# Splitting the early layernorm tiles and the last w1 quantisation piece between engines, with statistics, w1 maxima, w1 loads and warm-up matmuls rescheduled

A Trainium2 kernel in raw Bass, reviewed for correctness before it was run.

## The reference

~~~python
import numpy as np
import jax
import jax.numpy as jnp
def _softmax(x, axis=-1):
    return jax.nn.softmax(x, axis=axis)
def _gelu(x):
    return jax.nn.gelu(x, approximate=True)
def _silu(x):
    return jax.nn.silu(x)
def _sigmoid(x):
    return jax.nn.sigmoid(x)
def _layernorm(x, axis=-1, eps=1e-05):
    m = jnp.mean(x, axis=axis, keepdims=True)
    v = jnp.var(x, axis=axis, keepdims=True)
    return (x - m) / jnp.sqrt(v + eps)
def _scatter_add(tgt, idx, src, axis=0):
    return tgt.at[idx].add(src)
def _segment_sum(src, seg, n):
    return jax.ops.segment_sum(src, seg, n)
kernel_name = 'mk_flamingo_gated_d1_seqx_r2_5f55a1'
def setup_inputs(seed: int=0):
    np.random.seed(seed)
    _w = jnp.asarray
    def _rec_inputs():
        import jax
        import jax.numpy as jnp
        _rk = jax.random.key(seed)
        x = -0.000125 + 0.9999 * jax.random.normal(jax.random.fold_in(_rk, 1), (8, 512, 512), jnp.float32)
        _lenS = 512 - jax.random.randint(jax.random.fold_in(_rk, 7), (8,), 0, max(1, 512 // 4) + 1, jnp.int32)
        _lenS2 = 512 - jax.random.randint(jax.random.fold_in(_rk, 8), (8,), 0, max(1, 512 // 4) + 1, jnp.int32)
        _ctx_1024P = jax.random.normal(jax.random.fold_in(_rk, 11), (8, 16, 512), jnp.float32)
        _ctx_1024c = jax.random.dirichlet(jax.random.fold_in(_rk, 511), 0.3 * jnp.ones((16,), jnp.float32), (8, 512))
        _ctx_1024t = jnp.einsum('bsk,bkd->bsd', _ctx_1024c, _ctx_1024P)
        _ctx_1024t = _ctx_1024t * jax.lax.rsqrt(jnp.mean(jnp.square(_ctx_1024t)) + 1e-12) * 0.953939
        ctx_1024 = -1.52775e-05 + 0.999936 * (_ctx_1024t + 0.3 * jax.random.normal(jax.random.fold_in(_rk, 611), (8, 512, 512), jnp.float32))
        _g = jax.random.normal(jax.random.fold_in(_rk, 9001), (2, 1), jnp.float32)
        _g = jnp.sign(_g) * jnp.maximum(jnp.abs(_g), 1.0) + (_g == 0) * 1.0
        g_xattn = _g[0]
        g_ffn = _g[1]
        return (x, ctx_1024, g_xattn, g_ffn)
    x, ctx_1024, g_xattn, g_ffn = _rec_inputs()
    def _L0_xattn_setup():
        import jax, jax.numpy as jnp
        import numpy as np
        N_HEADS = 4
        IN_FEATURES = 512
        def _channel_attention(qm, km, vm, scale):
            b, n, c = qm.shape
            d = c // N_HEADS
            qh = qm.reshape(b, n, N_HEADS, d).transpose(0, 2, 3, 1)
            kh = km.reshape(b, n, N_HEADS, d).transpose(0, 2, 3, 1)
            vh = vm.reshape(b, n, N_HEADS, d).transpose(0, 2, 3, 1)
            scores = jnp.einsum('bhdn,bhen->bhde', qh, kh) * scale
            attn = jax.nn.softmax(scores, axis=-1)
            out = jnp.einsum('bhde,bhen->bhdn', attn, vh)
            return out.transpose(0, 3, 1, 2).reshape(b, n, c)
        key = jax.random.key(seed)
        ks = jax.random.split(key, 20)
        B, HW, C = (2, 8192, 512)
        inp = {'q': jax.random.normal(ks[0], (B, HW, C), dtype=jnp.float32), 'k': jax.random.normal(ks[1], (B, HW, C), dtype=jnp.float32), 'v': jax.random.normal(ks[2], (B, HW, C), dtype=jnp.float32)}
        names = ['wqg', 'bqg', 'wkg', 'bkg', 'wvg', 'bvg', 'wql', 'bql', 'wkl', 'bkl', 'wvl', 'bvl', 'wp', 'bp']
        for i, n in enumerate(names):
            inp[n] = jax.random.normal(ks[3 + i], (C,), dtype=jnp.float32)
        return inp
    _L0_xattn_all = _L0_xattn_setup()
    _L0_xattn_in = {k: v for k, v in _L0_xattn_all.items() if k in ('wqg', 'bqg', 'wkg', 'bkg', 'wvg', 'bvg', 'wql', 'bql', 'wkl', 'bkl', 'wvl', 'bvl', 'wp', 'bp')}
    del _L0_xattn_all
    def _L0_ffn_setup():
        import jax, jax.numpy as jnp
        import numpy as np
        QP = 127.0
        MIN_RANGE = 1e-06
        def _ste_round(x):
            return x + jax.lax.stop_gradient(jnp.round(x) - x)
        def _quant_per_tensor(x):
            scale = jnp.maximum(jnp.max(jnp.abs(x)), MIN_RANGE) / QP
            return (_ste_round(x / scale), scale)
        def _qlinear(x2d, w, b):
            xq, sx = _quant_per_tensor(x2d)
            wq, sw = _quant_per_tensor(w)
            out = jnp.matmul(xq, wq.T) + b[None, :]
            return out * (sw * sx)
        key = jax.random.key(seed)
        k = jax.random.split(key, 5)
        B, N, D, H = (8, 512, 512, 2048)
        return {'x': jax.random.normal(k[0], (B, N, D), dtype=jnp.float32), 'w1': jax.random.normal(k[1], (H, D), dtype=jnp.float32) * 0.02, 'b1': jax.random.normal(k[2], (H,), dtype=jnp.float32) * 0.02, 'w2': jax.random.normal(k[3], (D, H), dtype=jnp.float32) * 0.02, 'b2': jax.random.normal(k[4], (D,), dtype=jnp.float32) * 0.02}
    _L0_ffn_all = _L0_ffn_setup()
    _L0_ffn_in = {k: v for k, v in _L0_ffn_all.items() if k in ('w1', 'b1', 'w2', 'b2')}
    del _L0_ffn_all
    return {'x': x, 'ctx_1024': ctx_1024, 'g_xattn': g_xattn, 'g_ffn': g_ffn, 'L0_xattn_wqg': _L0_xattn_in['wqg'], 'L0_xattn_bqg': _L0_xattn_in['bqg'], 'L0_xattn_wkg': _L0_xattn_in['wkg'], 'L0_xattn_bkg': _L0_xattn_in['bkg'], 'L0_xattn_wvg': _L0_xattn_in['wvg'], 'L0_xattn_bvg': _L0_xattn_in['bvg'], 'L0_xattn_wql': _L0_xattn_in['wql'], 'L0_xattn_bql': _L0_xattn_in['bql'], 'L0_xattn_wkl': _L0_xattn_in['wkl'], 'L0_xattn_bkl': _L0_xattn_in['bkl'], 'L0_xattn_wvl': _L0_xattn_in['wvl'], 'L0_xattn_bvl': _L0_xattn_in['bvl'], 'L0_xattn_wp': _L0_xattn_in['wp'], 'L0_xattn_bp': _L0_xattn_in['bp'], 'L0_ffn_w1': _L0_ffn_in['w1'], 'L0_ffn_b1': _L0_ffn_in['b1'], 'L0_ffn_w2': _L0_ffn_in['w2'], 'L0_ffn_b2': _L0_ffn_in['b2']}
def reference(x, ctx_1024, g_xattn, g_ffn, L0_xattn_wqg, L0_xattn_bqg, L0_xattn_wkg, L0_xattn_bkg, L0_xattn_wvg, L0_xattn_bvg, L0_xattn_wql, L0_xattn_bql, L0_xattn_wkl, L0_xattn_bkl, L0_xattn_wvl, L0_xattn_bvl, L0_xattn_wp, L0_xattn_bp, L0_ffn_w1, L0_ffn_b1, L0_ffn_w2, L0_ffn_b2):
    import jax
    import jax.numpy as jnp
    def _L0_xattn_ref(q, k, v, wqg, bqg, wkg, bkg, wvg, bvg, wql, bql, wkl, bkl, wvl, bvl, wp, bp):
        import jax, jax.numpy as jnp
        import numpy as np
        N_HEADS = 4
        IN_FEATURES = 512
        def _channel_attention(qm, km, vm, scale):
            b, n, c = qm.shape
            d = c // N_HEADS
            qh = qm.reshape(b, n, N_HEADS, d).transpose(0, 2, 3, 1)
            kh = km.reshape(b, n, N_HEADS, d).transpose(0, 2, 3, 1)
            vh = vm.reshape(b, n, N_HEADS, d).transpose(0, 2, 3, 1)
            scores = jnp.einsum('bhdn,bhen->bhde', qh, kh) * scale
            attn = jax.nn.softmax(scores, axis=-1)
            out = jnp.einsum('bhde,bhen->bhdn', attn, vh)
            return out.transpose(0, 3, 1, 2).reshape(b, n, c)
        scale = IN_FEATURES ** (-0.5)
        att_global = _channel_attention(q * wqg + bqg, k * wkg + bkg, v * wvg + bvg, scale)
        att_local = _channel_attention(q * wql + bql, k * wkl + bkl, v * wvl + bvl, scale)
        att = att_global + att_local
        return 2.0 * att * wp + bp
    def _L0_ffn_ref(x, w1, b1, w2, b2):
        import jax, jax.numpy as jnp
        import numpy as np
        QP = 127.0
        MIN_RANGE = 1e-06
        def _ste_round(x):
            return x + jax.lax.stop_gradient(jnp.round(x) - x)
        def _quant_per_tensor(x):
            scale = jnp.maximum(jnp.max(jnp.abs(x)), MIN_RANGE) / QP
            return (_ste_round(x / scale), scale)
        def _qlinear(x2d, w, b):
            xq, sx = _quant_per_tensor(x2d)
            wq, sw = _quant_per_tensor(w)
            out = jnp.matmul(xq, wq.T) + b[None, :]
            return out * (sw * sx)
        B, N, D = x.shape
        h = _qlinear(x.reshape(-1, D), w1, b1)
        h = jax.nn.gelu(h, approximate=False)
        o = _qlinear(h, w2, b2)
        return o.reshape(B, N, -1)
    x = x + jnp.tanh(g_xattn[0]) * _L0_xattn_ref(_layernorm(x, axis=-1), ctx_1024, ctx_1024, L0_xattn_wqg, L0_xattn_bqg, L0_xattn_wkg, L0_xattn_bkg, L0_xattn_wvg, L0_xattn_bvg, L0_xattn_wql, L0_xattn_bql, L0_xattn_wkl, L0_xattn_bkl, L0_xattn_wvl, L0_xattn_bvl, L0_xattn_wp, L0_xattn_bp)
    x = x + jnp.tanh(g_ffn[0]) * _L0_ffn_ref(_layernorm(x, axis=-1), L0_ffn_w1, L0_ffn_b1, L0_ffn_w2, L0_ffn_b2)
    return x
_drawn_inputs = setup_inputs
def setup_inputs(seed=0):
    import zlib
    import numpy as np
    out = dict(_drawn_inputs(seed))
    spreads = {}
    factors = {}
    for name, (base, spread) in spreads.items():
        noise = np.random.default_rng([zlib.crc32(name.encode()), seed]).standard_normal(out[name].shape)
        drawn = base * np.exp(spread * noise) if base else spread * noise
        out[name] = jnp.asarray(drawn.astype(out[name].dtype))
    for name, factor in factors.items():
        out[name] = (out[name] * factor).astype(out[name].dtype)
    return out
~~~

## The kernel before

This version passed the check below.

Parts that the change does not touch are left out, as marked.

~~~python
from contextlib import ExitStack
import concourse.bass as bass
from concourse import mybir
P = 128
F32 = mybir.dt.float32
BF16 = mybir.dt.bfloat16
ALU = mybir.AluOpType
ACT = mybir.ActivationFunctionType
AX = mybir.AxisListType
EPS = 1e-5
QP = 127.0
MIN_RANGE = 1e-6
MAGIC = 12582912.0
def gated_xattn_ffn(nc, x, ctx, ctxT, gates, cols, turned, b2, rows, blocks, w1T, w2T, out):
    B, N, D = x.shape
    HID = w1T.shape[1]
    NH = D // P
    NT = N // P
    KH = HID // P
    T = B * NT
    SCALE = float(D) ** -0.5
    PIECES = 8
    PW = NH * HID // PIECES
    SLOTS = 3
    CH = 4
    CW = KH // CH * N
    SPILLED = B - SLOTS
    MAXIMA = B * CH - 2 + 2 * KH // CH
    HEAD = P + 1
# ... lines 30 to 35 left out
    spill = nc.dram_tensor("spilled_hidden", (SPILLED * CH, P, CW), F32, kind="Internal").ap()
    with ExitStack() as es:
        def sb(name, shape, dt):
            return es.enter_context(nc.sbuf_tensor(name, shape, dt))
        def sem(name):
            return es.enter_context(nc.semaphore(name))
        X = sb("X", [P, B, NT, D], F32)
# ... lines 43 to 53 left out
        nmean1 = sb("nmean1", [P, NT], F32)
        rstd1 = sb("rstd1", [P, NT], F32)
        nmr1 = sb("nmr1", [P, NT], F32)
        half = sb("half", [P, T], F32)
        acol = sb("acol", [P, 65], F32)
        wp2 = sb("wp2", [P, 2 * NH], F32)
        nb = sb("nb", [P, 2 * NH], F32)
        Z = sb("Z", [P, 2 * NH], F32)
# ... lines 62 to 71 left out
        sc = sb("sc", [P, 24], F32)
        (W1MAX, W1ALL, SW1, ISW1, W2MAX, W2ALL, SW2, ISW2, XMAX, XALL, XROOT, SX, ISX, S1,
         HMAX, HALL, SH, ISH, S2) = (sc[:, i:i + 1] for i in range(19))
        w1max, w2max4 = hmax[:, 0:4 * NH], hmax[:, 4 * NH:4 * NH + CH]
# ... lines 76 to 82 left out
        cT_sb = [cut(NT * D).rearrange("p (h i n) -> p h i n", h=NH, i=NT) for _ in range(2)]
        q_sb = [cut(NT * D).rearrange("p (i h d) -> p i h d", i=NT, h=NH) for _ in range(2)]
        sq_sb = cut(NT * D).rearrange("p (i d) -> p i d", i=NT)
        E_sb = cut(2 * D).rearrange("p (j e) -> p j e", e=P)
# ... lines 87 to 91 left out
        ones = cut(P)
        w_stage = flat[:, 2 * CH * CW:]
        w2f = w2q[:, :].bitcast(F32)
        Tn_sb = w2f[:, 0:1024].rearrange("p (j e) -> p j e", e=P)
# ... lines 96 to 104 left out
        b2t = mid[:, 0:512]
        hq = w1q[:, :].rearrange("p (c k n) -> p c k n", c=CH, n=N)
        WQ, BQ, WV, BV = \
            [[colv[:, (4 * g + c) * NH:(4 * g + c + 1) * NH] for g in range(2)] for c in range(4)]
        WP = colv[:, 8 * NH:9 * NH]
        B1 = colv[:, 9 * NH:9 * NH + KH]
        PS = es.enter_context(nc.psum_tensor("PS", [P, 8, 512], F32))
# ... lines 112 to 117 left out
        OUT_BANK = [0, 1, 6, 7]
        def spread(bank):
            return PS[:, bank, 0:P]
        H_BANK = [0, 1, 2, 3, 6, 7]
# ... lines 122 to 131 left out
        first_in = sem("first_in")
        w1_in = [sem(f"w1_in{k}") for k in range(NH)]
        w2_in = [sem(f"w2_in{n}") for n in range(2)]
        zeroed = sem("zeroed")
        ident_ready = sem("ident_ready")
        ones_ready = sem("ones_ready")
        consts = sem("consts")
        tanh_ready = sem("tanh_ready")
        setup = sem("setup")
        bn_done, aggr_done, ln_step, nmr_done = (sem(n) for n in ("bn_done", "aggr_done", "ln_step", "nmr_done"))
        q_done, ks_step, g_done, sk_done, rh_done = (sem(n) for n in
            ("q_done", "ks_step", "g_done", "sk_done", "rh_done"))
        kc_done, ya_done = sem("kc_done"), sem("ya_done")
        a_done, aT_done, L_done, r_done = (sem(n) for n in ("a_done", "aT_done", "L_done", "r_done"))
        gw_done, s_done, exp_done = (sem(n) for n in ("gw_done", "s_done", "exp_done"))
        rz_done, rw_done, en_done, t_done, tn_done, tl_done = (sem(n) for n in
            ("rz_done", "rw_done", "en_done", "t_done", "tn_done", "tl_done"))
        m_done, c_done, row_done = (sem(n) for n in ("m_done", "c_done", "row_done"))
        o_done, x2_done, nm_done, sq_done, mxd_done = (sem(n) for n in
            ("o_done", "x2_done", "nm_done", "sq_done", "mxd_done"))
        ve_done, last_ve, rstd_done = sem("ve_done"), sem("last_ve"), sem("rstd_done")
        w1_step, w1y_done, w1q_done = (sem(n) for n in ("w1_step", "w1y_done", "w1q_done"))
        w1_all, w2_all, x_all, h_all = (sem(n) for n in ("w1_all", "w2_all", "x_all", "h_all"))
        w2_step, w2y_done, w2q_done = (sem(n) for n in ("w2_step", "w2y_done", "w2q_done"))
        xs_step, xs_pow, scales = (sem(n) for n in ("xs_step", "xs_pow", "scales"))
# ... lines 157 to 176 left out
        def out_parts(p, i):
            return [(0, D // 2), (D // 2, D // 2)] if isinstance(p, int) and (p, i) == (B - 1, NT - 1) else [(0, D)]
        block = es.enter_context(nc.Block())
        @block.sync
        def _(sp):
            def load_x(b):
                sp.dma_start(X[:, b, :, :], x_v[b]).then_inc(x_in[b], 16)
            def load_k(b):
                wait(sp, ks_step, 3 * (b - 1))
                wait(sp, g_done, b - 1)
                sp.dma_start(k_sb[b % 2][:, :, :, 0:P],
                             ctx_v[b].rearrange("p i (h e) -> p i h e", h=NH)).then_inc(k_in[b % 2], 16)
            def load_cT(b):
                wait(sp, o_done, 4 * (b - 1))
                sp.dma_start(cT_sb[b % 2], ctxT[b]).then_inc(cT_in[b % 2], 16)
            def load_w1(k):
                sp.dma_start(w_stage.rearrange("p (k a n) -> p k a n", k=NH, n=PW)[:, k], w1_v[:, k]).then_inc(w1_in[k], 16)
            def load_w2(q):
                sp.wait_ge(w1q_done, q + 1)
                sp.dma_start(w_stage[:, bass.ds(q * PW, PW)].rearrange("p (k n) -> p k n", n=D),
                             w2_v[q]).then_inc(w2_in[2 * q // PIECES], 16)
            sp.dma_start(X[:, 0, 0:2, :], x_v[0][:, 0:2, :]).then_inc(first_in, 16)
            sp.dma_start(X[:, 0, 2:4, :], x_v[0][:, 2:4, :]).then_inc(x_in[0], 16)
            load_k(0)
            load_x(1)
            load_w1(0)
            load_k(1)
            load_x(2)
            load_cT(0)
            load_w1(1)
            load_k(2)
            load_x(3)
            load_cT(1)
            for b in range(2, B):
                if b + 1 < B:
                    load_k(b + 1)
                if b + 2 < B:
                    load_x(b + 2)
                load_cT(b)
                if b in (2, 3):
                    load_w1(b)
            for q in range(PIECES):
                load_w2(q)
            for g in range(SPILLED):
                for c in range(CH):
                    sp.wait_ge(gelu_done, KH * g + (c + 1) * KH // CH + len(H_BANK))
                    sp.dma_start(spill[g * CH + c], ring[:, (g % SLOTS) * CH + c, :]).then_inc(spilled[g % SLOTS], 16)
            for p in range(B):
                if p + SLOTS < B:
                    g, s = (p + SLOTS + SPILLED) % B, (p + SPILLED) % SLOTS
                    for c in range(CH):
                        sp.wait_ge(hq_done, KH * p + (c + 1) * KH // CH)
                        if p == 0 and c == 0:
                            for n in range(SLOTS):
                                sp.wait_ge(spilled[n], 16 * CH * len(range(n, SPILLED, SLOTS)) + 1)
                        sp.dma_start(ring[:, s * CH + c, :], spill[g * CH + c]).then_inc(back_in[s][c], 16)
                if p >= 1:
                    g = (p - 1 + SPILLED) % B
                    sp.wait_ge(out_done, NT * (p + 2))
                    sp.dma_start(out_v[g], X[:, g, :, :]).then_inc(stored, 16)
            g = (B - 1 + SPILLED) % B
            parts = [(i, a, n) for i in range(NT) for a, n in out_parts(B - 1, i)]
            for m, (i, a, n) in enumerate(parts):
                sp.wait_ge(out_done, NT * (B + 1) + m + 1)
                sp.dma_start(out_v[g, :, i, a:a + n], X[:, g, i, a:a + n]).then_inc(stored, 16)
            sp.wait_ge(stored, 16 * (B - 1 + len(parts)))
        @block.gpsimd
        def _(pool):
# ... lines 245 to 261 left out
            def rstd_x(b):
                pool.wait_ge(aggr_done, 4 * b + 4)
                wait(pool, q_done, 4 * b)
                nc.gpsimd.tensor_scalar(ve1[:, :], mv[:, :, 1], EPS, 1.0, ALU.add, ALU.mult).then_inc(ln_step, 1)
                nc.gpsimd.tensor_scalar(nmean1[:, :], mv[:, :, 0], -1.0, 1.0, ALU.mult, ALU.mult).then_inc(ln_step, 1)
                pool.wait_ge(ln_step, 3 * b + 2)
                nc.gpsimd.tensor_tensor(rstd1[:, :], ve1[:, :], half[:, 0:NT], ALU.pow).then_inc(ln_step, 1)
                pool.wait_ge(ln_step, 3 * b + 3)
                nc.gpsimd.tensor_tensor(nmr1[:, :], nmean1[:, :], rstd1[:, :], ALU.mult).then_inc(nmr_done, 1)
            def key_sum(b):
                pool.wait_ge(k_in[b % 2], loads(b))
                wait(pool, sk_done, b)
                k = k_sb[b % 2]
                nc.gpsimd.tensor_tensor(ksum, k[:, 0, :, 0:P], k[:, 1, :, 0:P], ALU.add).then_inc(ks_step, 1)
                for i in range(2, NT):
                    pool.wait_ge(ks_step, 3 * b + i - 1)
                    nc.gpsimd.tensor_tensor(ksum, ksum, k[:, i, :, 0:P], ALU.add).then_inc(ks_step, 1)
            def key_rows(b):
                pool.wait_ge(kc_done, b - 1)
                nc.gpsimd.tensor_tensor(Rh[0:64, :], Rh[0:64, :], rowc[0:64, :], ALU.mult).then_inc(rh_done, 1)
            def weighted(b):
# ... lines 283 to 288 left out
            def rstd_out(b):
                if b < B - 1:
                    pool.wait_ge(sq_done, 4 * b + 4)
                    nc.gpsimd.tensor_scalar(ve2[:, 4 * b:4 * b + 4], ssq[:, 4 * b:4 * b + 4], 1.0 / D, EPS,
                                            ALU.mult, ALU.add).then_inc(ve_done, 1)
                if b < B - 1:
                    pool.wait_ge(ve_done, b + 1)
                else:
                    pool.wait_ge(last_ve, 1)
                nc.gpsimd.tensor_tensor(rstd[:, 4 * b:4 * b + 4], ve2[:, 4 * b:4 * b + 4], half[:, 0:4],
                                        ALU.pow).then_inc(rstd_done, 1)
            def quantise_w1(q):
                pool.wait_ge(w1_step, 4 * NH + 4)
                w = w_stage[:, q * PW:q * PW + PW]
                nc.gpsimd.tensor_scalar(w, w, ISW1, MAGIC, ALU.mult, ALU.add).then_inc(w1y_done, 1)
                pool.wait_ge(w1y_done, q + 1)
                nc.gpsimd.tensor_scalar(w1q[:, q * PW:q * PW + PW], w, -MAGIC, 1.0, ALU.add, ALU.mult).then_inc(w1q_done, 1)
            pool.wait_ge(consts, 9)
            for b in range(-2, B + 1):
# ... lines 308 to 310 left out
                    key_rows(b + 1)
                if b + 2 < B:
                    key_sum(b + 2)
                if 1 <= b < B:
                    rstd_out(b - 1)
                if b == B - 2:
                    quantise_w1(0)
                    quantise_w1(1)
                    pool.wait_ge(en_done, 8 * B)
                    for q in range(2, 5):
                        quantise_w1(q)
                if b == B - 1:
                    for q in range(5, PIECES):
                        quantise_w1(q)
                if b == B:
                    rstd_out(b - 1)
                if 0 <= b < B - 2:
                    weighted(b + 1)
            pool.wait_ge(xs_step, 4)
            nc.gpsimd.tensor_tensor(XROOT, XALL, half[:, 0:1], ALU.pow).then_inc(xs_pow, 1)
            pool.wait_ge(w2_step, 8)
            pool.wait_ge(mxd_done, B)
            for n, q in enumerate(range(CH)):
                w = w_stage[:, q * CW:(q + 1) * CW]
                nc.gpsimd.tensor_scalar(w, w, ISW2, MAGIC, ALU.mult, ALU.add).then_inc(w2y_done, 1)
                pool.wait_ge(w2y_done, n + 1)
                nc.gpsimd.tensor_scalar(w2q[:, q * CW:(q + 1) * CW], w, -MAGIC, 1.0,
                                        ALU.add, ALU.mult).then_inc(w2q_done, 1)
        @block.scalar
        def _(act):
# ... lines 341 to 347 left out
            def squares(b, tiles):
                out = q_sb[0].rearrange("p i h d -> p i (h d)") if b == B - 1 else sq_sb
                if b < B - 1:
                    wait(act, mxd_done, b)
# ... lines 352 to 370 left out
            def key_copy(b):
                act.wait_ge(sk_done, b + 1)
                act.wait_ge(r_done, b)
                nc.scalar.activation(Rh[0:64, :], psK, ACT.Identity, scale=1.0, bias=acol[0:64, 64:65]).then_inc(kc_done, 1)
            def left_rows(b):
                act.wait_ge(aT_done, b + 1)
                wait(act, r_done, b)
                nc.scalar.activation(L_sb[0:64, :], psA, ACT.Copy).then_inc(L_done, 1)
            def local_out(b):
                wait(act, o_done, 4 * (b - 1))
                for h in range(NH):
                    nc.scalar.activation(M_sb[b % 2][:, h, :], psT[:, NH + h, :], ACT.Copy,
                                         scale=WV[1][:, h:h + 1]).then_inc(tl_done, 1)
            def normalise(b):
                act.wait_ge(nmr_done, b + 1)
                wait(act, g_done, b - 1)
                for i in range(NT):
                    nc.scalar.activation(q_sb[b % 2][:, i].rearrange("p h d -> p (h d)"), X[:, b, i, :], ACT.Identity,
                                         scale=rstd1[:, i:i + 1], bias=nmr1[:, i:i + 1]).then_inc(q_done, 1)
            def exponentials(b):
                wait(act, t_done, b)
                wait(act, rz_done, b)
                for j in range(2 * NH):
                    act.wait_ge(s_done, 8 * b + j + 1)
                    nc.scalar.activation(E_sb[:, j, :], S_sb[:, j, :], ACT.Exp, scale=-1.0, bias=nb[:, j:j + 1],
                                         accum_out=Z[:, j:j + 1]).then_inc(exp_done, 1)
            normalise(0)
            act.wait_ge(cols_in, 16)
            act.wait_ge(spread_done, 1)
# ... lines 400 to 403 left out
            left_rows(0)
            normalise(1)
            exponentials(0)
            for g in range(2):
# ... lines 408 to 411 left out
            for b in range(B):
# ... lines 413 to 418 left out
                if b + 2 < B:
                    normalise(b + 2)
                if b + 1 < B:
                    exponentials(b + 1)
                if b == B - 2:
                    squares(b, range(NT - 1))
                elif b == B - 1:
                    squares(b - 1, range(NT - 1, NT))
                    squares(b, range(NT))
                else:
                    squares(b, range(NT))
            nc.scalar.preload_act_table(ACT.Gelu)
            act.wait_ge(t_done, B)
            act.wait_ge(xs_step, 7)
            for i in (1, 3):
                nc.scalar.activation(ring[:, 3, i * D:(i + 1) * D], X[:, 0, i, :], ACT.Identity,
                                     scale=rstd[:, i:i + 1], bias=nmr1[:, i:i + 1]).then_inc(ya_done, 1)
            act.wait_ge(scales, 1)
            def group(g, s, turn, last):
# ... lines 438 to 453 left out
            for k in range(2 * KH // CH):
                r = ring[:, (SPILLED % SLOTS) * CH + k // (KH // CH), k % (KH // CH) * N:(k % (KH // CH) + 1) * N]
                nc.scalar.activation(r, r, ACT.Copy, scale=ISH, bias=MAGIC).then_inc(hy_done, 1)
            def chunk(s, turn, c):
                act.wait_ge(back_in[s][c], 16 * turn + 1)
                r = ring[:, s * CH + c, :]
                nc.scalar.activation(r, r, ACT.Copy, scale=ISH, bias=MAGIC).then_inc(hy_done, KH // CH)
            def position(p, g, s, turn, par):
                for c in range(2 if p == 0 else 1, CH):
                    chunk(s, turn, c)
                if not (isinstance(p, int) and p == B - 1):
                    n = (s + 1) % SLOTS
                    chunk(n, turn + (1 if n == SPILLED % SLOTS else 0), 0)
            positions(act, position)
        @block.vector
        def _(dve):
            V = nc.vector
            dve.sem_inc(out_done, 2 * NT)
            def statistics(b):
                for i in range(NT):
                    if i == 0:
                        dve.wait_ge(first_in if b == 0 else x_in[b], 16)
                        wait(dve, aggr_done, 4 * b)
                    if b == 0 and i == 2:
                        dve.wait_ge(x_in[0], 16)
                    V.bn_stats(st[:, i, :], X[:, b, i, :]).then_inc(bn_done, 1)
                wait(dve, nmr_done, b)
                for i in range(NT):
                    dve.wait_ge(bn_done, 4 * b + i + 1)
                    V.bn_aggr(mv[:, i, :], st[:, i, :]).then_inc(aggr_done, 1)
            def columns(b):
# ... lines 485 to 499 left out
            def key_rows(b):
                dve.wait_ge(sk_done, b + 1)
                wait(dve, r_done, b)
                V.scalar_tensor_tensor(Rh[0:64, :], psK, acol[0:64, 64:65], rowc[0:64, :], ALU.add,
                                       ALU.mult).then_inc(rh_done, 1)
            def scores(b):
                dve.wait_ge(r_done, b + 1)
                dve.wait_ge(gw_done, 2 * b + 2)
                for j in range(2 * NH):
                    V.tensor_tensor_reduce(S_sb[:, j, :], S_sb[:, j, :], psR[:, j, :], -SCALE, 3.0e38, ALU.add, ALU.min,
                                           nb[:, j:j + 1]).then_inc(s_done, 1)
            def largest_square(b):
                dve.wait_ge(sq_done, 4 * b + 4)
                V.tensor_reduce(mxd[:, 4 * b:4 * b + 4], sq_sb, AX.X, ALU.max).then_inc(mxd_done, 1)
            def largest_of_tiles(b, tiles):
                out = q_sb[0].rearrange("p i h d -> p i (h d)") if b == B - 1 else sq_sb
                for i in tiles:
                    dve.wait_ge(sq_done, 4 * b + i + 1)
                    mm = V.tensor_reduce(mxd[:, 4 * b + i:4 * b + i + 1], out[:, i], AX.X, ALU.max)
                if NT - 1 in tiles:
                    mm.then_inc(mxd_done, 1)
            def w1_max(pieces):
                for n in pieces:
                    dve.wait_ge(w1_in[n // 4], 16)
                    V.tensor_reduce(w1max[:, n:n + 1], w_stage[:, n * HID // 4:(n + 1) * HID // 4], AX.X, ALU.max,
                                    apply_absolute_value=True).then_inc(w1_step, 1)
            def w1_scale():
                dve.wait_ge(w1_all, 1)
                V.tensor_reduce(W1ALL, spread(6), AX.X, ALU.max).then_inc(w1_step, 1)
                dve.wait_ge(w1_step, 4 * NH + 2)
                V.tensor_scalar(SW1, W1ALL, MIN_RANGE, 1.0 / QP, ALU.max, ALU.mult).then_inc(w1_step, 1)
                dve.wait_ge(w1_step, 4 * NH + 3)
                V.reciprocal(ISW1, SW1).then_inc(w1_step, 1)
            def w2_max(k):
                dve.wait_ge(w2_in[k // 2], 16 * PIECES // 2)
                V.tensor_reduce(w2max4[:, k:k + 1], w_stage[:, k * CW:(k + 1) * CW], AX.X, ALU.max,
                                apply_absolute_value=True).then_inc(w2_step, 1)
            def reciprocals(b):
                dve.wait_ge(exp_done, 8 * b + 8)
                wait(dve, rw_done, b)
                V.reciprocal(rZ[:, :], Z[:, :]).then_inc(rz_done, 1)
            def weighted(b):
                dve.wait_ge(rz_done, b + 1)
                V.tensor_tensor(rw[:, :], rZ[:, :], wp2[:, :], ALU.mult).then_inc(rw_done, 1)
                dve.wait_ge(rw_done, b + 1)
                for j in range(2 * NH):
                    V.tensor_scalar(E_sb[:, j, :], E_sb[:, j, :], rw[:, j:j + 1], None, ALU.mult).then_inc(en_done, 1)
            def constant_row(b):
                dve.wait_ge(scaled, 2 * NH + 3)
                dve.wait_ge(c_done, b + 1)
                wait(dve, o_done, 4 * b)
                V.tensor_tensor(c_sb, psC, bpt, ALU.add).then_inc(row_done, 1)
            def value_weights(b):
                dve.wait_ge(tn_done, 2 * b + 1)
                for h in range(NH):
                    dve.wait_ge(tl_done, NH * b + h + 1)
                    V.scalar_tensor_tensor(M_sb[b % 2][:, h, :], psT[:, h, :], WV[0][:, h:h + 1], M_sb[b % 2][:, h, :],
                                           ALU.mult, ALU.add).then_inc(m_done, 1)
            def add_product(b, tiles):
                for i in tiles:
                    dve.wait_ge(o_done, 4 * b + i + 1)
                    V.scalar_tensor_tensor(X[:, b, i, :], PS[:, OUT_BANK[i], :], 1.0, X[:, b, i, :], ALU.mult, ALU.add,
                                           accum_out=sums[:, 4 * b + i:4 * b + i + 1]).then_inc(x2_done, 1)
            def weight_constants():
                dve.wait_ge(cols_in, 16)
                dve.wait_ge(tanh_ready, 1)
                for g in range(2):
                    V.tensor_scalar(wp2[:, NH * g:NH * g + NH], WP, 2.0, tg[:, 0:1], ALU.mult, ALU.mult)
                dve.wait_ge(ident_ready, 1)
                V.tensor_copy(identb[:, :], ident[:, :]).then_inc(setup, 1)
                dve.wait_ge(setup, 1)
            statistics(0)
            weight_constants()
            statistics(1)
            w1_max(range(0, 3))
            dve.wait_ge(blocks_in, 32)
            for b in range(-1, B):
                if 1 <= b and b + 2 < B:
                    statistics(b + 2)
                if b == B - 2:
                    w1_max(range(13, 16))
                if b + 1 < B:
                    columns(b + 1)
                    products(b + 1)
                if 1 <= b < B - 2:
                    w1_max([b + 7])
                if b == B - 2:
                    dve.wait_ge(w1_step, 4 * NH)
                    V.tensor_reduce(W1MAX, w1max, AX.X, ALU.max).then_inc(w1_step, 1)
                if 1 <= b < B - 1:
                    largest_square(b - 1)
                if b == -1:
                    key_rows(0)
                    w1_max([3])
                if b == 0:
                    key_rows(1)
                    w1_max(range(4, 6))
                if b == B - 2:
                    w1_scale()
                if b == B - 1:
                    largest_of_tiles(b - 1, range(NT - 1))
                    value_weights(b)
                    constant_row(b)
                    largest_of_tiles(b - 1, range(NT - 1, NT))
                elif b >= 0:
                    constant_row(b)
                    value_weights(b)
                if b + 1 < B:
                    scores(b + 1)
                if b == -1:
                    statistics(2)
                    reciprocals(0)
                    weighted(0)
                if b == 0:
                    w1_max(range(6, 8))
                if b >= 0:
                    add_product(b, range(NT - 1))
                    if b + 1 < B:
                        reciprocals(b + 1)
                    if b + 2 == B:
                        weighted(b + 1)
                    add_product(b, range(NT - 1, NT))
            largest_of_tiles(B - 1, range(NT))
            V.tensor_scalar(ve2[:, T - 4:T], ssq[:, T - 4:T], 1.0 / D, EPS, ALU.mult, ALU.add).then_inc(last_ve, 1)
            dve.wait_ge(ve_done, B - 1)
            dve.wait_ge(last_ve, 1)
            V.reciprocal(sums[:, :], ve2[:, :]).then_inc(xs_step, 1)
            dve.wait_ge(mxd_done, B)
            dve.wait_ge(xs_step, 1)
            V.tensor_tensor(mxd[:, :], mxd[:, :], sums[:, :], ALU.mult).then_inc(xs_step, 1)
            dve.wait_ge(xs_step, 2)
            V.tensor_reduce(XMAX, mxd[:, :], AX.X, ALU.max).then_inc(xs_step, 1)
            dve.wait_ge(x_all, 1)
            V.tensor_reduce(XALL, spread(3), AX.X, ALU.max).then_inc(xs_step, 1)
            dve.wait_ge(xs_pow, 1)
# ... lines 635 to 638 left out
            dve.wait_ge(xs_step, 6)
            V.tensor_tensor(nmr1[:, :], nmean[:, 0:NT], rstd[:, 0:NT], ALU.mult).then_inc(xs_step, 1)
            def x_scale():
                V.reciprocal(SX, ISX).then_inc(xs_step, 1)
# ... lines 643 to 646 left out
            def quantise_x(g, s, turn):
                if isinstance(g, int) and g == 2:
                    s = 1
                    dve.wait_ge(xT_done, 2)
                    dve.wait_ge(xq_done, 8)
                else:
                    dve.wait_ge(spilled[s], 16 * CH * turn + 1)
                if isinstance(g, int) and g >= SLOTS:
# ... lines 655 to 659 left out
                def normal(i, inc):
                    V.tensor_scalar(yt[:, i, :], X[:, g, i, :],
                                    nmean[:, bass.ds(4 * g + i, 1)], rstd[:, bass.ds(4 * g + i, 1)],
                                    ALU.add, ALU.mult).then_inc(y_done, inc)
                def to_integers(i):
                    if i % 2 == 0:
                        dve.wait_ge(y_done, i + 2)
                    else:
                        dve.wait_ge(ya_done, (i + 1) // 2)
                    V.tensor_scalar(xq[:, i * D:(i + 1) * D], yt[:, i, :], MAGIC, MAGIC, ALU.add,
                                    ALU.subtract).then_inc(xq_done, 1)
                if first:
                    normal(0, 2)
                    normal(2, 2)
                    for i in range(NT):
                        to_integers(i)
                else:
                    for i in range(NT):
                        normal(i, 1)
                    dve.wait_ge(y_done, 4 * g + 4)
                    V.tensor_scalar(xq, yt.rearrange("p i d -> p (i d)"), MAGIC, MAGIC, ALU.add,
                                    ALU.subtract).then_inc(xq_done, 4)
            def evacuate(g, s):
# ... lines 683 to 735 left out
            def finish(p, g, par):
                dve.wait_ge(xb_done, 2 * p + 2)
                for i in range(NT):
                    dve.wait_ge(product_done, NT * p + i + 2)
                    for a, n in out_parts(p, i):
                        xi = X[:, g, i, a:a + n]
                        V.scalar_tensor_tensor(xi, PS[:, par * NT + i, a:a + n], S2, xi,
                                               ALU.mult, ALU.add).then_inc(out_done, 1)
            def chunk(p, s, c):
                dve.wait_ge(hy_done, KH * p + (c + 1) * KH // CH)
# ... lines 746 to 751 left out
            for k in range(2 * KH // CH):
                c, n = k // (KH // CH), k % (KH // CH)
                dve.wait_ge(hy_done, k + 1)
                V.tensor_scalar(hq[:, c, n], ring[:, (SPILLED % SLOTS) * CH + c, n * N:(n + 1) * N], MAGIC, None,
                                ALU.subtract).then_inc(hq_done, 1)
            for c in range(2, CH - 1):
# ... lines 758 to 761 left out
            def add_bias(g, half):
                xg = X[:, g, 2 * half:2 * half + 2, :]
                V.tensor_tensor(xg, xg, b2t.rearrange("p (i d) -> p i d", i=1).to_broadcast([P, 2, D]),
                                ALU.add).then_inc(xb_done, 1)
            def position(p, g, s, turn, par):
                chunk(p, s, CH - 1)
                if not (isinstance(p, int) and p == B - 1):
                    for c in range(CH - 1):
                        if c < 2:
                            add_bias(g, c)
                        chunk(p + 1, (s + 1) % SLOTS, c)
                else:
                    add_bias(g, 0)
                    add_bias(g, 1)
# ... lines 776 to 779 left out
        def _(pe):
            def keep_warm(n, bank=2):
                for _ in range(n):
                    nc.tensor.matmul(PS[:, bank, 0:P], ident[:, :], ident[:, :], start=True, stop=True)
            def across(bank, column):
                return nc.tensor.transpose(spread(bank), column.to_broadcast([P, P]), ident[:, :])
            def gram(b):
                pe.wait_ge(k_in[b % 2], loads(b))
                pe.wait_ge(q_done, 4 * b + 4)
                for h in range(NH):
                    if h % 2 == 0:
                        wait(pe, x2_done, 4 * (b - 2) + h // 2 + 1)
                    for i in range(NT):
                        mm = nc.tensor.matmul(psG[:, h // 2, h % 2, :], q_sb[b % 2][:, i, h, :], k_sb[b % 2][:, i, h, :],
                                              start=(i == 0), stop=(i == NT - 1))
                mm.then_inc(g_done, 1)
# ... lines 796 to 836 left out
                for i in range(NT):
                    for h in range(NH):
                        mm = nc.tensor.matmul(PS[:, OUT_BANK[i], h * P:(h + 1) * P], cT_sb[b % 2][:, h, i, :],
                                              M_sb[b % 2][:, h, :], start=False, stop=(h == NH - 1))
                    mm.then_inc(o_done, 1)
            pe.wait_ge(ident_ready, 1)
            keep_warm(8, 6)
            pe.wait_ge(ones_ready, 1)
            pe.wait_ge(rows_in, 16)
            for n, bank in enumerate((2, 3, 7)):
                mm = nc.tensor.matmul(PS[:, bank, :], ones[0:1, :], row_vectors[:, n * D:(n + 1) * D], start=True, stop=True)
            mm.then_inc(spread_done, 1)
            keep_warm(2, 6)
            pe.wait_ge(nmr_done, 1)
            keep_warm(3, 6)
            for i in range(NT - 1):
                pe.wait_ge(q_done, i + 1)
                keep_warm(2, 6)
            pe.wait_ge(consts, 9)
            for b in range(-1, B):
                if b + 1 < B:
                    gram(b + 1)
                if b == B - 1:
                    pe.wait_ge(scaled, 2 * NH)
                    pe.wait_ge(m_done, 4 * b)
                    pe.wait_ge(tn_done, 2 * b)
                    keep_warm(4, 2)
                if b >= 0:
                    turn_weights(b)
                if b == B - 1:
                    pe.wait_ge(s_done, 8 * B)
                    keep_warm(4, 4)
                if b + 1 < B:
                    key_sums(b + 1)
# ... lines 871 to 873 left out
                if b == B - 2:
                    pe.wait_ge(w1_step, 4 * NH + 1)
                    across(6, W1MAX).then_inc(w1_all, 1)
                if b + 1 < B:
                    rank_terms(b + 1)
                if b == -1:
                    pe.wait_ge(s_done, 2)
                    keep_warm(2, 6)
                if b == B - 2:
                    pe.wait_ge(w1_step, 4 * NH + 2)
                if b >= 0:
                    value_product(b)
# ... lines 886 to 895 left out
            pe.sem_inc(gelu_done, len(H_BANK))
            w1v = w1q[:, :].rearrange("p (k n) -> p k n", k=NH)
            for i in range(NT):
                pe.wait_ge(sq_done, NT * (B - 1) + i + 1)
                keep_warm(3)
            pe.wait_ge(rstd_done, B - 1)
            keep_warm(4)
            pe.wait_ge(mxd_done, B)
            keep_warm(4)
            pe.wait_ge(xs_step, 3)
            across(3, XMAX).then_inc(x_all, 1)
            keep_warm(3)
            pe.wait_ge(xs_step, 4)
            keep_warm(4)
            pe.wait_ge(xs_step, 6)
            keep_warm(3)
            transposes(0, 0)
            pe.wait_ge(w1q_done, PIECES)
            def group(g, s, turn, last):
                for h in range(KH):
                    if g == 1 and h == 1:
                        pe.wait_ge(xqT_done, 5)
                        pe.wait_ge(w2_step, 5)
                        across(4, W2MAX).then_inc(w2_all, 1)
                    if h == (KH // 2 if g == 0 else KH // 4 if g == 1 else 3 * KH // 4) and not last:
                        if g == 1:
                            pe.wait_ge(w2_step, 6)
                        transposes(g + 1, (s + 1) % SLOTS)
                    pe.wait_ge(gelu_done, KH * g + h + 1)
                    for k in range(NH):
# ... lines 926 to 933 left out
            for k in range(KH // CH):
                pe.wait_ge(gelu_done, KH * B - KH // CH + k + 1 + len(H_BANK))
                keep_warm(1, 4)
            pe.wait_ge(hm_done, MAXIMA)
            keep_warm(1, 4)
            pe.wait_ge(hs_step, 1)
            across(5, HMAX).then_inc(h_all, 1)
            keep_warm(4, 4)
            pe.wait_ge(hscale, 1)
            keep_warm(3, 4)
            def position(p, g, s, turn, par):
                pe.wait_ge(out_done, NT * (p + 1))
# ... lines 946 to 960 left out
_OUT = ((8, 512, 512), "float32")
def kernel(**inputs):
# ... lines 963 to 967 left out
    B, N, D = v["x"].shape
    NH = D // P
# ... lines 970 to 1004 left out
    args = [nc.dram_tensor(n, a.shape, mb.dt.from_np(a.dtype), kind="ExternalInput").ap() for n, a in arrays.items()]
    args.append(nc.dram_tensor("out_0", _OUT[0], mb.dt.from_np(np.dtype(_OUT[1])), kind="ExternalOutput").ap())
# ... lines 1007 to 1010 left out
~~~

## The change

The change shortens the start-up path by sharing the normalisation of batches 0 and 1: ScalarE writes tiles 0 and 1 of `q_sb`, VectorE writes tiles 2 and 3, and both count on `q_done`. It also moves the last of the eight w1 quantisation pieces from GpSimd to VectorE, with a new semaphore `w1v_done`. The w1 maxima, `statistics(2)` and two w1 loads are moved to places where VectorE and the DMA queue have slack. The PE warm-up before the first `gram` is trimmed to match the shorter wait.

~~~diff
--- before.py
+++ after.py
@@ -140,9 +140,9 @@
         setup = sem("setup")
         bn_done, aggr_done, ln_step, nmr_done = (sem(n) for n in ("bn_done", "aggr_done", "ln_step", "nmr_done"))
         q_done, ks_step, g_done, sk_done, rh_done = (sem(n) for n in
             ("q_done", "ks_step", "g_done", "sk_done", "rh_done"))
-        kc_done, ya_done = sem("kc_done"), sem("ya_done")
+        kc_done, ya_done, w1v_done = sem("kc_done"), sem("ya_done"), sem("w1v_done")
         a_done, aT_done, L_done, r_done = (sem(n) for n in ("a_done", "aT_done", "L_done", "r_done"))
         gw_done, s_done, exp_done = (sem(n) for n in ("gw_done", "s_done", "exp_done"))
         rz_done, rw_done, en_done, t_done, tn_done, tl_done = (sem(n) for n in
             ("rz_done", "rw_done", "en_done", "t_done", "tn_done", "tl_done"))
@@ -191,9 +191,12 @@
                 sp.dma_start(cT_sb[b % 2], ctxT[b]).then_inc(cT_in[b % 2], 16)
             def load_w1(k):
                 sp.dma_start(w_stage.rearrange("p (k a n) -> p k a n", k=NH, n=PW)[:, k], w1_v[:, k]).then_inc(w1_in[k], 16)
             def load_w2(q):
-                sp.wait_ge(w1q_done, q + 1)
+                if q < PIECES - 1:
+                    sp.wait_ge(w1q_done, q + 1)
+                else:
+                    sp.wait_ge(w1v_done, 1)
                 sp.dma_start(w_stage[:, bass.ds(q * PW, PW)].rearrange("p (k n) -> p k n", n=D),
                              w2_v[q]).then_inc(w2_in[2 * q // PIECES], 16)
             sp.dma_start(X[:, 0, 0:2, :], x_v[0][:, 0:2, :]).then_inc(first_in, 16)
             sp.dma_start(X[:, 0, 2:4, :], x_v[0][:, 2:4, :]).then_inc(x_in[0], 16)
@@ -206,16 +209,17 @@
             load_w1(1)
             load_k(2)
             load_x(3)
             load_cT(1)
+            load_w1(2)
             for b in range(2, B):
                 if b + 1 < B:
                     load_k(b + 1)
                 if b + 2 < B:
                     load_x(b + 2)
                 load_cT(b)
-                if b in (2, 3):
-                    load_w1(b)
+                if b == 2:
+                    load_w1(3)
             for q in range(PIECES):
                 load_w2(q)
             for g in range(SPILLED):
                 for c in range(CH):
@@ -319,9 +323,9 @@
                     pool.wait_ge(en_done, 8 * B)
                     for q in range(2, 5):
                         quantise_w1(q)
                 if b == B - 1:
-                    for q in range(5, PIECES):
+                    for q in range(5, PIECES - 1):
                         quantise_w1(q)
                 if b == B:
                     rstd_out(b - 1)
                 if 0 <= b < B - 2:
@@ -383,9 +387,9 @@
                                          scale=WV[1][:, h:h + 1]).then_inc(tl_done, 1)
             def normalise(b):
                 act.wait_ge(nmr_done, b + 1)
                 wait(act, g_done, b - 1)
-                for i in range(NT):
+                for i in range(NT if b > 1 else 2):
                     nc.scalar.activation(q_sb[b % 2][:, i].rearrange("p h d -> p (h d)"), X[:, b, i, :], ACT.Identity,
                                          scale=rstd1[:, i:i + 1], bias=nmr1[:, i:i + 1]).then_inc(q_done, 1)
             def exponentials(b):
                 wait(act, t_done, b)
@@ -468,8 +472,13 @@
         @block.vector
         def _(dve):
             V = nc.vector
             dve.sem_inc(out_done, 2 * NT)
+            def normalise(b):
+                dve.wait_ge(nmr_done, b + 1)
+                for i in (2, 3):
+                    V.tensor_scalar(q_sb[b % 2][:, i].rearrange("p h d -> p (h d)"), X[:, b, i, :], rstd1[:, i:i + 1],
+                                    nmr1[:, i:i + 1], ALU.mult, ALU.add).then_inc(q_done, 1)
             def statistics(b):
                 for i in range(NT):
                     if i == 0:
                         dve.wait_ge(first_in if b == 0 else x_in[b], 16)
@@ -533,8 +542,13 @@
             def w2_max(k):
                 dve.wait_ge(w2_in[k // 2], 16 * PIECES // 2)
                 V.tensor_reduce(w2max4[:, k:k + 1], w_stage[:, k * CW:(k + 1) * CW], AX.X, ALU.max,
                                 apply_absolute_value=True).then_inc(w2_step, 1)
+            def quantise_last_w1():
+                w = w_stage[:, (PIECES - 1) * PW:PIECES * PW]
+                V.tensor_scalar(w, w, ISW1, MAGIC, ALU.mult, ALU.add).then_inc(w1_step, 1)
+                dve.wait_ge(w1_step, 4 * NH + 5)
+                V.tensor_scalar(w1q[:, (PIECES - 1) * PW:PIECES * PW], w, -MAGIC, 1.0, ALU.add, ALU.mult).then_inc(w1v_done, 1)
             def reciprocals(b):
                 dve.wait_ge(exp_done, 8 * b + 8)
                 wait(dve, rw_done, b)
                 V.reciprocal(rZ[:, :], Z[:, :]).then_inc(rz_done, 1)
@@ -569,57 +583,61 @@
                 V.tensor_copy(identb[:, :], ident[:, :]).then_inc(setup, 1)
                 dve.wait_ge(setup, 1)
             statistics(0)
             weight_constants()
+            normalise(0)
             statistics(1)
-            w1_max(range(0, 3))
             dve.wait_ge(blocks_in, 32)
             for b in range(-1, B):
                 if 1 <= b and b + 2 < B:
                     statistics(b + 2)
                 if b == B - 2:
-                    w1_max(range(13, 16))
+                    w1_max(range(10, 16))
                 if b + 1 < B:
                     columns(b + 1)
                     products(b + 1)
                 if 1 <= b < B - 2:
-                    w1_max([b + 7])
+                    w1_max([b + 4])
                 if b == B - 2:
                     dve.wait_ge(w1_step, 4 * NH)
                     V.tensor_reduce(W1MAX, w1max, AX.X, ALU.max).then_inc(w1_step, 1)
                 if 1 <= b < B - 1:
                     largest_square(b - 1)
                 if b == -1:
                     key_rows(0)
-                    w1_max([3])
+                    normalise(1)
                 if b == 0:
                     key_rows(1)
-                    w1_max(range(4, 6))
                 if b == B - 2:
                     w1_scale()
                 if b == B - 1:
                     largest_of_tiles(b - 1, range(NT - 1))
                     value_weights(b)
                     constant_row(b)
                     largest_of_tiles(b - 1, range(NT - 1, NT))
+                    quantise_last_w1()
                 elif b >= 0:
+                    if b == 0:
+                        statistics(2)
                     constant_row(b)
                     value_weights(b)
                 if b + 1 < B:
                     scores(b + 1)
                 if b == -1:
-                    statistics(2)
+                    w1_max(range(0, 2))
                     reciprocals(0)
                     weighted(0)
                 if b == 0:
-                    w1_max(range(6, 8))
+                    w1_max(range(2, 4))
                 if b >= 0:
                     add_product(b, range(NT - 1))
                     if b + 1 < B:
                         reciprocals(b + 1)
                     if b + 2 == B:
                         weighted(b + 1)
                     add_product(b, range(NT - 1, NT))
+                    if b == 0:
+                        w1_max([4])
             largest_of_tiles(B - 1, range(NT))
             V.tensor_scalar(ve2[:, T - 4:T], ssq[:, T - 4:T], 1.0 / D, EPS, ALU.mult, ALU.add).then_inc(last_ve, 1)
             dve.wait_ge(ve_done, B - 1)
             dve.wait_ge(last_ve, 1)
@@ -845,14 +863,12 @@
             pe.wait_ge(rows_in, 16)
             for n, bank in enumerate((2, 3, 7)):
                 mm = nc.tensor.matmul(PS[:, bank, :], ones[0:1, :], row_vectors[:, n * D:(n + 1) * D], start=True, stop=True)
             mm.then_inc(spread_done, 1)
+            pe.wait_ge(nmr_done, 1)
             keep_warm(2, 6)
-            pe.wait_ge(nmr_done, 1)
-            keep_warm(3, 6)
-            for i in range(NT - 1):
-                pe.wait_ge(q_done, i + 1)
-                keep_warm(2, 6)
+            pe.wait_ge(q_done, 1)
+            keep_warm(2, 6)
             pe.wait_ge(consts, 9)
             for b in range(-1, B):
                 if b + 1 < B:
                     gram(b + 1)
@@ -909,9 +925,10 @@
             keep_warm(4)
             pe.wait_ge(xs_step, 6)
             keep_warm(3)
             transposes(0, 0)
-            pe.wait_ge(w1q_done, PIECES)
+            pe.wait_ge(w1q_done, PIECES - 1)
+            pe.wait_ge(w1v_done, 1)
             def group(g, s, turn, last):
                 for h in range(KH):
                     if g == 1 and h == 1:
                         pe.wait_ge(xqT_done, 5)
~~~

## The check

The check is the build for the chip, then a run in the instruction-level simulator with its race detector on. The run must end, and the outputs must be finite and agree with the reference within bounds. The ways it can end:

A. it passes
B. a data race: two accesses to the same memory (SBUF, PSUM or DRAM) that nothing orders, a PSUM bank conflict among them
C. a semaphore race: a wait that different increments can meet, or an increment or clear that is not ordered with a wait and can change what the wait sees
D. deadlock or hang: instructions wait on each other for ever, whether the build finds the cycle, the simulator stops, or the run times out
E. NaN or inf turns up in an output or on the way
F. wrong values: finite, but they differ from the reference by more than the check allows
G. a read of memory that was never written or still holds another tile's data, or an access out of bounds
H. the build refuses the kernel: no space, an operand or instruction that the hardware rules do not allow, or a check of the builder such as low-precision accumulation
I. the chip stops the program with an error

## The review, before the run

**`q_done`, now with two producers (highest risk).** For b = 0 and 1, ScalarE adds 2 (`range(NT if b > 1 else 2)`) and VectorE adds 2 (`for i in (2, 3)`). Both start from the same condition, `nmr_done >= b + 1`, and nothing orders one against the other.

- Full-count waits are sound. `gram(0)` waits for 4 and needs all four increments. Batch 1 cannot leak in early: `normalise(1)` on either engine needs `nmr_done >= 2`. That comes from `rstd_x(1)`, which first waits for `q_done` 4.
- The same holds at 8, through `rstd_x(2)`. These waits also protect `rstd1` and `nmr1` from being rewritten while VectorE reads them.
- The partial wait is different. The PE prelude keeps `pe.wait_ge(q_done, 1)` before `keep_warm(2, 6)`. Value 1 can be reached by ScalarE's tile 0 or by VectorE's tile 2.
- Before the change ScalarE alone counted, so the first increment was unique. Now two unordered increments can meet the wait, and the other engine's increment is unordered with it.
- The data is unharmed, because the warm-up matmuls read only `ident` and `gram` waits again. A detector that checks which increments satisfy a wait has grounds to report it.

**VectorE `normalise` data.** `X[:, 0, 2:4]` is covered by the `x_in[0]` wait in `statistics(0)`, and `X[:, 1]` by `statistics(1)`. `mult` then `add` with `rstd1` and `nmr1` matches the ScalarE affine. `q_sb[0]` and `q_sb[1]` have no earlier reader. From b = 2 on, ScalarE overwrites every tile only after `g_done`.

**Deadlock.** `normalise(0)` waits for `rstd_x(0)`, which needs only `statistics(0)` and the constants. `normalise(1)` needs `aggr_done` 8 and `q_done` 4, both reached earlier.

`statistics(2)` now follows `key_rows(1)`, which needs `sk_done` 2 and so `key_sum(1)`. By the indices that are shown, GpSimd runs that at b = -1, before `rstd_x(2)` at b = 0. No cycle appears.

**w1 maxima.** The pieces are 0–1, 2–3, 4, then `b + 4` for b = 1..5 (5–9), then 10–15. That is 16 pieces, each once, so `w1_step` reaches 4·NH = 16. W1MAX makes 17, W1ALL 18, SW1 19 and ISW1 20. The new first step makes 21, which matches `4 * NH + 5`.

**Early w1 loads.** `load_w1(2)` now follows `load_k(2)`, which waits for `g_done` 1. `load_w1(3)` still follows the `o_done` wait in `load_cT(2)`. `w_stage` is the third ring slot, and each maximum waits on its own `w1_in`.

**Last w1 piece.**
- ISW1 is read with no direct wait in `quantise_last_w1`. The order still exists: `scores(B-1)` comes after `w1_scale` on VectorE, ScalarE's exponentials wait on it, and `reciprocals(B-1)` waits for `exp_done`.
- GpSimd formerly reached this piece after `sq_done` 28. VectorE reaches it after the same count in `largest_of_tiles(b - 1, range(NT - 1, NT))`, so anything aliased with that part of `w1q` keeps its protection.
- GpSimd now counts 7 on `w1q_done`. SP waits for 1..7 and then `w1v_done`; PE waits for `PIECES - 1` and `w1v_done`. These counts agree.
- The formula, magic rounding and bf16 output are unchanged, and VectorE computes in fp32.

**PSUM.** The warm-up still writes bank 6 from PE only, with fewer matmuls. No new PSUM reader or writer appears.

**Build.** One more semaphore is added, and the trn2 limit is 256 per core. The scalar operands are fp32 `[P, 1]` columns, and the operand shapes match.

Least trusted: `pe.wait_ge(q_done, 1)`, a pacing wait left on a semaphore that two unordered engines now increment.

Chances: A 0.31, B 0.04, C 0.57, D 0.04, E 0.005, F 0.01, G 0.01, H 0.01, I 0.005.

Forecast: C.

## The result

The version failed with a semaphore race.

~~~text
SemaphoreRace: PE (I-2300) waits for semaphore $136 q_done >= 1, which can be met by DVE (I-1333) (incremented it to 1) and also by Activation (I-549) (incremented it to 3), Activation (I-550) (incremented it to 4): on hardware the wait may pass after either.
~~~

## The repair

A later version passed the same check. Against the failing version:

~~~diff
--- before.py
+++ after.py
@@ -859,21 +859,19 @@
                     mm.then_inc(o_done, 1)
             pe.wait_ge(ident_ready, 1)
             keep_warm(8, 6)
             pe.wait_ge(ones_ready, 1)
             pe.wait_ge(rows_in, 16)
             for n, bank in enumerate((2, 3, 7)):
                 mm = nc.tensor.matmul(PS[:, bank, :], ones[0:1, :], row_vectors[:, n * D:(n + 1) * D], start=True, stop=True)
             mm.then_inc(spread_done, 1)
             pe.wait_ge(nmr_done, 1)
-            keep_warm(2, 6)
-            pe.wait_ge(q_done, 1)
-            keep_warm(2, 6)
+            keep_warm(4, 6)
             pe.wait_ge(consts, 9)
             for b in range(-1, B):
                 if b + 1 < B:
                     gram(b + 1)
                 if b == B - 1:
                     pe.wait_ge(scaled, 2 * NH)
                     pe.wait_ge(m_done, 4 * b)
                     pe.wait_ge(tn_done, 2 * b)
                     keep_warm(4, 2)
~~~

## Why

**The lines.** The change gave `q_done` a second producer for batches 0 and 1. ScalarE now runs `for i in range(NT if b > 1 else 2)`, which adds 2. VectorE's new `normalise` runs `for i in (2, 3)`, which adds another 2.

Each engine begins after `nmr_done >= b + 1`, and neither waits for the other. In the PE prelude the change kept one wait below the full count:

`pe.wait_ge(q_done, 1)`

**How the message comes about.** The values in the message all belong to batch 0. `normalise(1)` on either engine needs `nmr_done >= 2`, and `rstd_x(1)` must first pass `wait(pool, q_done, 4 * b)` with b = 1, so 4.

Batch 0 therefore supplies exactly four increments, two per engine. In the simulated run DVE (I-1333) took the count to 1, and Activation (I-549) and (I-550) took it to 3 and 4. By elimination the step to 2 was VectorE's other one.

Had ScalarE run ahead, its tile 0 would have been the increment that reached 1. The wait at 1 thus has no single releasing increment: VectorE's tile 2 or ScalarE's tile 0 can meet it. The tool reports that as "on hardware the wait may pass after either".

**Why the old version passed.** Its PE prelude had `pe.wait_ge(q_done, i + 1)` for 1, 2 and 3. ScalarE alone counted then, so the increments came in one engine's order and each partial value meant one definite tile. Splitting the producer took that meaning away.

**Why the other waits stand.** `gram(b)` waits for `4 * b + 4`. For batch 0 that value is reached only when all four increments have arrived, whichever engine is last. `rstd_x` uses `4 * b`, again a full batch. The later version keeps the split and these waits and passed, so two producers on one semaphore were accepted here, where these waits need every increment.

**The repair.** The line that counts is the removal of `pe.wait_ge(q_done, 1)`. With it gone, no partial wait on `q_done` is left in the lines shown.

This cures the fault and does not merely hide it, because the wait guarded no data. What followed it was `keep_warm(2, 6)`, which multiplies `ident` by itself into bank 6. The first reader of `q_sb` on PE is `gram`, with its own full wait.

Merging two `keep_warm(2, 6)` calls into `keep_warm(4, 6)` keeps the same four matmuls, and has nothing to do with the race. The last w1 piece, the moved maxima and statistics, and the earlier w1 loads stay as they were in the failing version, so the repair shows that they were not this fault.

**Not settled.** Raising the wait to `pe.wait_ge(q_done, 4)`, or giving VectorE its own semaphore and changing the other `q_done` waits to match, should also remove the ambiguity; both are not run. How much the warm-up pacing changes without the wait is not shown.

## On a chip

The wait could pass after either engine's increment on a chip, but no wrong value should follow: the code behind it only runs `keep_warm` matmuls on `ident`, and `gram` waits for all four increments. The effect would be on warm-up timing only; this rests on the code and the tool message, as no chip run is shown.

## The review in hindsight

The forecast was right in letter and line. The step that decided it was to treat partial and full counts apart: "Value 1 can be reached by ScalarE's tile 0 or by VectorE's tile 2", while 4 and 8 need every increment. It also saw that the data is unharmed and did not let that argue the fault away, since the check judges the wait itself.

One side claim went further than the code shown. The deadlock paragraph places "`rstd_x(2)` at b = 0" under "the indices that are shown", but the lines of GpSimd's loop that call `rstd_x` are left out. The conclusion that no cycle appears was borne out, since the later version keeps that order and passed.

## What to carry to other kernels

When a loop that increments one semaphore is split between two engines, list every wait on that semaphore and compare its value with the total of all increments up to that point. For a wait at the full total, check also that no engine can add increments of the next batch before all of this batch's have arrived; a wait below that total may no longer name one event. Include waits that only pace the engine, such as those around warm-up matmuls: the check reported such a wait here although no data depended on it. If nothing relies on such a wait, neither the next instructions or any later ones on that engine nor another engine that waits for its later increments, it can be removed.
